# A change to a kernel

A Trainium2 kernel in Tile for eight cores. Each change is traced through the code before it is run; then its result is given, and at the end why.

## The inputs

From the reference program:

~~~python
kernel_name = 'mk_hybrid_d1_jaxref_r8_493cba'
~~~

The reference program's inputs, by name, type and shape, before any split over the cores:

~~~text
L0_attn_a_hidden_states: bfloat16 [4, 256, 512]
L0_attn_a_w_attn: bfloat16 [512, 1536]
L0_attn_a_b_attn: bfloat16 [1536]
L0_attn_a_w_proj: bfloat16 [512, 512]
L0_attn_a_b_proj: bfloat16 [512]
L0_attn_b_w_gate: bfloat16 [1376, 512]
L0_attn_b_w_up: bfloat16 [1376, 512]
L0_attn_b_w_down: bfloat16 [512, 1376]
L0_ffn_gate_w: bfloat16 [513, 3]
L0_ffn_gate_b: bfloat16 [3]
L0_ffn_w1: bfloat16 [3, 512, 512]
L0_ffn_b1: bfloat16 [3, 512]
L0_ffn_w2: bfloat16 [3, 512, 512]
L0_ffn_b2: bfloat16 [3, 512]
~~~

## The kernel

This version passes the check below. Parts that the changes do not touch are left out, as marked.

~~~python
import math
import ml_dtypes
import numpy as np
import concourse.bass as bass
import concourse.tile as tile
from concourse import mybir
from concourse.libnrt import PhysicalAddress
from concourse.replica_groups import get_dma_mask_from_physical, logical_to_physical_core_id
AF = mybir.ActivationFunctionType
ALU = mybir.AluOpType
AX = mybir.AxisListType
ET = mybir.EngineType
BF = mybir.dt.bfloat16
F32 = mybir.dt.float32
NEG = -1.0e30
ALLC = [list(range(8))]
SHARD = ("core_a", "core_b", "hbm")
I_FF = 1376
HALF = 688
# ... lines 20 to 25 stand in the diff
        "L0_attn_a_hidden_states": (("core_a", "core_b"), None, None),
        "L0_attn_b_w_gate": (SHARD, None),
        "L0_attn_b_w_up": (SHARD, None),
        "L0_attn_b_w_down": (SHARD, None),
    }
def _tables():
    bf = ml_dtypes.bfloat16
    mtab = np.zeros((2, 128, 384), np.float32)
    for p in range(2):
        r, q = np.meshgrid(np.arange(128), np.arange(64), indexing="ij")
        m = np.where(r <= 2 * q + p, 0.0, NEG)
        z = np.zeros_like(m)
        mtab[p] = np.concatenate([m, m, m, m, z, m], axis=1)
    eye = np.eye(128, dtype=np.float32)
    ident = np.concatenate([eye, eye], axis=1).astype(bf)
    kaux = np.zeros((128, 2, 256), np.float32)
    base = 2.0 ** (-(2.0 ** (-(math.log2(32) - 3))))
    slopes = (np.float32(base) ** np.arange(1, 33, dtype=np.float32)).astype(np.float32)
    s_hi = slopes.astype(bf).astype(np.float32)
    s_lo = (slopes - s_hi).astype(bf).astype(np.float32)
    f32 = np.zeros((128, 32), np.float32)
    for j in range(4):
        for e in range(2):
            a = 32 * j + (16 if e == 0 else 0)
            kaux[a : a + 2, e, :] = 1.0
            kaux[a + 2 : a + 4, e, :] = np.arange(256)
            for i in range(4):
                h = 8 * i + 2 * j + e
                f32[a + 2, 2 * i + e] = s_hi[h]
                f32[a + 3, 2 * i + e] = s_lo[h]
    own = (np.arange(128) % 32) < 16
    f32[:, 8] = own
# ... lines 58 to 66 stand in the diff
        per[c, :, 0] = tok >= 76
        per[c, :, 1] = tok < 76
        per[c, :, 4:6] = 1.0
        per[c, :, 6:9] = 1.0 if c % 2 == 0 else 0.0
    bsel = np.zeros((128, 512), np.float32)
    for c in range(4):
        bsel[c, c * 128 : (c + 1) * 128] = 1.0
    return mtab.astype(bf), ident, kaux.reshape(128, 512).astype(bf), f32, per, bsel.astype(bf)
def kernel(tc, ins, outs):
    nc = tc.nc
    v, s, t_, g = nc.vector, nc.scalar, nc.tensor, nc.gpsimd
    mtab, ident, kauxt, f32t, per, bselt = _tables()
    d_mtab = nc.inline_tensor(mtab, name="c_mtab")
    d_ident = nc.inline_tensor(ident, name="c_ident")
    d_kaux = nc.inline_tensor(kauxt, name="c_kaux")
    d_f32 = nc.inline_tensor(f32t, name="c_f32")
    d_per = nc.inline_tensor(per, name="c_per")
    d_bsel = nc.inline_tensor(bselt, name="c_bsel")
    x = ins["L0_attn_a_hidden_states"]
    out = outs[0]
    def mm(out, lhsT, rhs, start=False, stop=False, **kw):
        return t_.matmul(out, lhsT=lhsT, rhs=rhs, start=start, stop=stop, skip_group_check=True, **kw)
    with tc.sbuf_pool(name="sb", bufs=1) as sb, tc.sbuf_pool(name="wk", bufs=2) as wk, tc.psum_pool(
        name="ps", bufs=1
    ) as ps, tc.manual_schedule(engines={ET.PE, ET.Activation, ET.DVE, ET.Pool, ET.SP}):
        nps = [0]
        def bank(tag, shape=None, dt=F32):
            nps[0] += 1
            return ps.tile(shape or [128, 512], dt, tag="b%d" % tag, name="ps%d_%d" % (tag, nps[0]))
        def target(arm, rank):
            phys = logical_to_physical_core_id(arm.logical - arm.logical % 8 + rank, 0)
            pa = PhysicalAddress.from_phys(phys)
            return dict(pid=pa.pnc, routing_id=pa.rid), get_dma_mask_from_physical(int(arm), phys)
        def T(shape, nm, dt=F32, **kw):
            return sb.tile(shape, dt, name=nm, **kw)
        ones = T([128, 512], "ones", BF)
        g.memset(ones[:], 1.0)
        xa = T([128, 2, 512], "xa", BF)
        xs = x[0].rearrange("(t p) d -> t p d", p=128)
        wa = T([128, 4, 1536], "wa", BF, tag="wa")
        wav = ins["L0_attn_a_w_attn"].rearrange("(k p) f -> p k f", p=128)
        bar = T([1, 1536], "bar", BF)
        idt = T([128, 256], "idt", BF)
        I1 = idt[:, 0:128]
        kaux = T([128, 2, 256], "kaux", BF)
        f32s = T([128, 32], "f32s")
        nc.sync.dma_start(out=xa[:, 0, :], in_=xs[0])
        s.dma_start(out=xa[:, 1, :], in_=xs[1])
        nc.sync.dma_start(out=idt[:], in_=d_ident[:, :])
        s.dma_start(out=bar[:], in_=ins["L0_attn_a_b_attn"].rearrange("(o f) -> o f", o=1))
        nc.sync.dma_start(out=wa[:, :, 512:1024], in_=wav[:, :, 512:1024])
        s.dma_start(out=wa[:, :, 0:512], in_=wav[:, :, 0:512])
        nc.sync.dma_start(out=kaux[:], in_=d_kaux.rearrange("p (e f) -> p e f", e=2))
        s.dma_start(out=f32s[:], in_=d_f32[:, :])
        pid = nc.sync.partition_id()
        par = pid % 2
        xr = T([128, 512], "xr", BF)
        ctab = T([128, 384], "ctab", BF)
        pers = T([128, 16], "pers")
        nc.sync.dma_start(out=ctab[:], in_=d_mtab[bass.ds(par, 1)].rearrange("o p f -> (o p) f"))
        nc.sync.dma_start(out=wa[:, :, 1024:1536], in_=wav[:, :, 1024:1536])
        wgs = T([128, 2, 512], "wgs", BF)
        wus = T([128, 2, 512], "wus", BF)
        wds = T([64, I_FF], "wds", BF)
        nc.sync.dma_start(out=wgs[:, 0, :], in_=ins["L0_attn_b_w_gate"][0:128, :])
        nc.sync.dma_start(out=wgs[0:44, 1, :], in_=ins["L0_attn_b_w_gate"][128:172, :])
        nc.sync.dma_start(out=wus[:, 0, :], in_=ins["L0_attn_b_w_up"][0:128, :])
        nc.sync.dma_start(out=wus[0:44, 1, :], in_=ins["L0_attn_b_w_up"][128:172, :])
        nc.sync.dma_start(out=wds[:], in_=ins["L0_attn_b_w_down"][:, :])
        xv = x[0].rearrange("(i two) d -> two i d", two=2)
        nc.sync.dma_start(out=xr[:], in_=xv[bass.ds(par, 1)].rearrange("o i d -> (o i) d"))
        nc.sync.dma_start(out=pers[:], in_=d_per[bass.ds(pid, 1)].rearrange("o p f -> (o p) f"))
        wp = T([128, 4, 512], "wp", BF)
        bpr = T([1, 512], "bpr", BF)
        gw = T([128, 4, 3], "gw", BF)
        gwb = T([128, 6], "gwb", BF)
        b1 = T([128, 3, 128], "b1", BF)
        b2 = T([128, 3, 512], "b2", BF)
        bsel = T([128, 512], "bsel", BF)
        g.memset(b1[:], 0.0)
        g.memset(b2[:], 0.0)
# ... lines 148 to 156 left out
        nc.sync.dma_start(out=b2[0:1], in_=ins["L0_ffn_b2"].rearrange("(o e) f -> o e f", o=1))
# ... lines 158 to 166 left out
        mhalf = T([128, 1], "mhalf")
        g.memset(mhalf[:], -0.5)
        vs = T([128, 2, 32, 17], "vs", BF)
        cpad = T([128, 8, 128], "cpad", BF)
        P = T([128, 8, 4, 256], "P", BF)
        vpid = v.partition_id()
        vpar = vpid % 2
        def warm(ps_ap, n, src=None):
            for _ in range(n):
                mm(ps_ap, ones[:, 0:128], ones[:] if src is None else src, start=True, stop=True)
        def ln_stats(st, src, c):
            v.bn_stats(out=st[:, c, :], in_=src)
        def ln_finish(dst, src, st, n):
            mv = wk.tile([128, 2], F32, name="ln_mv")
            rs = wk.tile([128, 1], F32, name="ln_rs")
            v.bn_aggr(out=mv[:], in_=st[:, 0:n, :])
            v.tensor_scalar(out=mv[:, 1:2], in0=mv[:, 1:2], scalar1=1e-5, scalar2=None, op0=ALU.add)
            g.tensor_tensor(out=rs[:], in0=mv[:, 1:2], in1=mhalf[:], op=ALU.pow)
            v.tensor_scalar(out=dst, in0=src, scalar1=mv[:, 0:1], scalar2=rs[:, 0:1], op0=ALU.subtract, op1=ALU.mult)
        KB = [bank(0), bank(4)]
        QB = bank(7)
        WB = bank(3)
        scr = T([128, 2], "scr")
        s.activation(out=scr[0:1, 0:1], in_=onef[0:1, 0:1], func=AF.Exp)
        warm(WB[:], 8)
        xT = T([128, 4, 256], "xT", BF)
        xq = T([128, 4, 128], "xq", BF)
        xn = [wk.tile([128, 512], BF, name="xn") for t in range(2)]
        sts = [wk.tile([128, 2, 6], F32, name="ln_st") for t in range(2)]
        for t in range(2):
            ln_stats(sts[t], xa[:, t, :], 0)
        for t in range(2):
            ln_finish(xn[t][:], xa[:, t, :], sts[t], 1)
        g.memset(vs[:], 1.0)
        g.memset(cpad[:], 0.0)
        g.memset(P[:, :, :, 0:64], 0.0)
        for t in range(2):
            pt = bank(5 + t, [128, 4, 128], BF)
            for k in range(4):
                t_.transpose(pt[:, k, :], xn[t][:, k * 128 : (k + 1) * 128], I1)
            if t == 0:
                for c in range(4):
                    mm(KB[c // 2][:, (c % 2) * 256 : (c % 2) * 256 + 256], bar[0:1, 512 + c * 128 : 640 + c * 128], ones[0:1, 0:256], start=(c % 2 == 0))
            else:
                for c in range(4):
                    mm(QB[:, c * 128 : c * 128 + 128], bar[0:1, c * 128 : c * 128 + 128], ones[0:1, 0:128], start=(c == 0))
                warm(WB[:], 2)
            s.copy(out=xT[:, :, t * 128 : t * 128 + 128], in_=pt[:])
            v.tensor_copy(
                out=xq[:, :, t * 64 : t * 64 + 64].rearrange("p k (o i) -> p k o i", o=1),
                in_=xT[:, :, t * 128 : t * 128 + 128].rearrange("p k (i two) -> p k two i", two=2)[:, :, bass.ds(vpar, 1), :],
# ... lines 218 to 220 left out
        for c in range(4):
            for k in range(4):
                mm(KB[c // 2][:, (c % 2) * 256 : (c % 2) * 256 + 256], wa[:, k, 512 + c * 128 : 640 + c * 128], xT[:, k, :], stop=(k == 3))
        for c in range(4):
            for k in range(4):
                mm(QB[:, c * 128 : c * 128 + 128], wa[:, k, c * 128 : c * 128 + 128], xq[:, k, :], stop=(k == 3))
        def evac_k(c):
            for e in range(2):
                v.scalar_tensor_tensor(
                    out=kT[:, 4 * c + e : 4 * c + e + 3 : 2, :], in0=KB[c][:].rearrange("p (i f) -> p i f", i=2),
                    scalar=f32s[:, 8 + e : 9 + e], in1=kaux[:, e : e + 1, :].to_broadcast([128, 2, 256]), op0=ALU.mult, op1=ALU.add,
                )
        evac_k(0)
        for c in range(4):
            for e in range(2):
                s.activation(
                    out=qT[:, 2 * c + e, 0:128], in_=QB[:, c * 128 : c * 128 + 128], func=AF.Identity,
                    scale=f32s[:, 10 + e : 11 + e], bias=f32s[:, 2 * c + e : 2 * c + e + 1],
                )
            g.tensor_copy(out=qT[:, 2 * c, 128:192], in_=qT[:, 2 * c, 0:64])
        VB = [bank(5), bank(6)]
        for t in range(2):
            mm(VB[t][:], ones[0:1, 0:128], bar[0:1, 1024:1536], start=True)
            for k in range(4):
                mm(VB[t][:], xT[:, k, t * 128 : t * 128 + 128], wa[:, k, 1024:1536], stop=(k == 3))
        for t in range(2):
            s.copy(out=vs[:, t, :, 0:16], in_=VB[t][:].rearrange("p (h c) -> p h c", c=16))
        wpk = T([128, WP], "wpk", BF)
        wall = T([128, 8, WP], "wall", BF)
        def mlp_weights():
            v.memset(wpk[:, 1376 + 640 :], 0.0)
            for i, w in enumerate((wgs, wus)):
                pt = bank(5 + i, [128, 4, NR], BF)
                for k in range(4):
                    t_.transpose(pt[:, k, 0:128], w[:, 0, k * 128 : (k + 1) * 128], I1)
                    t_.transpose(pt[:, k, 128:172], w[0:44, 1, k * 128 : (k + 1) * 128], I1[0:44, 0:44])
                s.copy(out=wpk[:, i * HALF : (i + 1) * HALF], in_=pt[:].rearrange("p k f -> p (k f)"))
            pt = bank(7, [128, 11, 64], BF)
            for k in range(11):
                n = min(128, I_FF - k * 128)
                t_.transpose(pt[0:n, k, :], wds[:, k * 128 : k * 128 + n], I1[0:64, 0:64])
            s.copy(out=wpk[:, 1376 : 1376 + 640], in_=pt[:, 0:10].rearrange("p k f -> p (k f)"))
            s.copy(out=wpk[0:96, 1376 + 640 :], in_=pt[0:96, 10])
            with tc.collective(replica_groups=ALLC, shared_outs=[wall[:]], sems=1, stream="w") as cc:
                inc = cc.remote_dma_broadcast_einops(wall[:], wpk[:], remote_sem=cc.sems[0], repeat="R p f -> S p R f")
                cc.wait_inc(cc.sems[0], inc, acquire=[wall[:]])
# ... lines 267 to 273 left out
        def pass1(i):
            S = [bank(j) for j in range(4)]
            for j in range(4):
                b = S[j]
                mm(b[:, 256:384], MM, I1, start=True)
                mm(b[:, 0:128], ZM, I1)
                mm(b[:, 128:256], MZ, I1)
            for e in range(2):
                tl = 2 * i + e
                for j in range(4):
                    r = slice(32 * j, 32 * j + 32)
                    q0 = 64 if e == 0 else 0
                    mm(S[j][:, e * 128 : e * 128 + 128], qT[r, tl, q0 : q0 + 128], kT[r, tl, 0:128])
            for e in range(2):
                tl = 2 * i + e
                for j in range(4):
                    r = slice(32 * j, 32 * j + 32)
                    mm(S[j][64 * e : 64 * e + 64, 256:384], qT[r, tl, 64:128], kT[r, tl, 128:256], stop=True)
            for j in range(4):
                v.tensor_reduce(out=mx[:, i, j, :], in_=S[j][:, 0:384].rearrange("p (b f) -> p b f", b=3), axis=AX.X, op=ALU.max)
        def chain(i, fill=None):
# ... lines 295 to 302 left out
            v.tensor_scalar(out=chi, in0=m, scalar1=-1.0, scalar2=None, op0=ALU.mult)
            fill(1)
            v.scalar_tensor_tensor(out=clo, in0=m, scalar=-1.0, in1=chi, op0=ALU.mult, op1=ALU.subtract)
        def to_q2(i):
            pq = bank(6, [128, 2, 128])
            mm(pq[:], I1, qT[:, 2 * i : 2 * i + 2, 0:128], start=True)
            mm(pq[:, 0, :], cpad[:, 2 * i, :], idt[:, 64:192])
            mm(pq[:, 1, :], cpad[:, 2 * i + 1, :], I1, stop=True)
            s.copy(out=q2[:, i], in_=pq[:])
        def pass2(i, a):
            bs = [bank(4), bank(5)]
            for jj in range(2):
                mm(bs[jj][:, 0:384].rearrange("p (e f) -> p e f", e=2)[:, :, 0:128], I1, ctab[:, 0:256], start=True)
            for e in range(2):
                tl = 2 * i + e
                for jj in range(2):
                    r = slice(32 * (2 * a + jj), 32 * (2 * a + jj) + 32)
                    mm(bs[jj][:, e * 192 : e * 192 + 64], kT[r, tl, 128:256], q2[r, i, e, 64:128])
                for jj in range(2):
                    r = slice(32 * (2 * a + jj), 32 * (2 * a + jj) + 32)
                    mm(bs[jj][:, e * 192 + 64 : e * 192 + 192], kT[r, tl, 0:128], q2[r, i, e, :], stop=(e == 1))
            for jj in range(2):
                s.activation(
                    out=P[:, 2 * i : 2 * i + 2, 2 * a + jj, 64:256], in_=bs[jj][:, 0:384].rearrange("p (e f) -> p e f", e=2), func=AF.Exp
                )
        pos = {}
        def pv(i, a):
            if a == 0:
                pos[i] = bank(7, [128, 8, 17])
            po = pos[i]
            for jj in range(2):
                j = 2 * a + jj
                for e in range(2):
                    mm(po[:, 2 * j + e, :], P[:, 2 * i + e, j, 0:128], vsv[:, 1, i, j, e, :], start=(j == 0 and e == 0))
                    mm(po[:, 2 * j + e, :], P[:, 2 * i + e, j, 128:256], vsv[:, 0, i, j, e, :], stop=(j == 3 and e == 1))
        recs = {}
        def norm(i, part):
            if part == 0:
                recs[i] = wk.tile([128, 8, 1], F32, name="rec")
                v.reciprocal(out=recs[i][:], in_=pos[i][:, :, 16:17])
            else:
                v.tensor_tensor(
                    out=attn[:, i, :].rearrange("p (h c) -> p h c", c=16), in0=pos[i][:, :, 0:16],
                    in1=recs[i][:].to_broadcast([128, 8, 16]), op=ALU.mult,
                )
        def attn_T(i):
            pt = bank(6, [128, 128], BF)
            t_.transpose(pt[:], attn[:, i, :], I1)
            s.copy(out=aT[:, i, :], in_=pt[:])
        pass1(0)
        chain(0)
        evac_k(1)
        mlp_weights()
        pass1(1)
        chain(1)
        to_q2(0)
        pass2(0, 0)
        pass2(0, 1)
        pass1(2)
        pv(0, 0)
        to_q2(1)
        pass2(1, 0)
        pv(0, 1)
        chain(2, lambda k: norm(0, k))
        pass2(1, 1)
        pass1(3)
        pv(1, 0)
        to_q2(2)
        pass2(2, 0)
        pv(1, 1)
        chain(3, lambda k: norm(1, k))
        pass2(2, 1)
        pv(2, 0)
        to_q2(3)
        pass2(3, 0)
        pv(2, 1)
        norm(2, 0)
        norm(2, 1)
        pass2(3, 1)
        attn_T(0)
        attn_T(1)
        pp = [bank(0), bank(1)]
        for c in range(2):
            mm(pp[c][:, 0:256], ones[0:1, 0:128], bpr[:, 256 * c : 256 * c + 256], start=True)
        def proj(i, c):
            mm(pp[c][:, 0:256], aT[:, i, :], wp[:, i, 256 * c : 256 * c + 256], stop=(i == 3))
        proj(0, 0)
        proj(0, 1)
        pv(3, 0)
        attn_T(2)
        proj(1, 0)
        proj(1, 1)
        pv(3, 1)
        proj(2, 0)
        proj(2, 1)
        norm(3, 0)
        norm(3, 1)
        attn_T(3)
        s.activation(out=scr[0:1, 0:1], in_=onef[0:1, 0:1], func=AF.Erf)
        x1 = T([128, 512], "x1")
        st = wk.tile([128, 2, 6], F32, name="ln_st")
        for c in range(2):
            h = slice(256 * c, 256 * c + 256)
# ... lines 406 to 431 stand in the diff
            pl, snp, tot = D[:, 0:3], D[0:1, 4:9], D[:, 16:21]
            for k in range(4):
                mm(pl, hT[:, k, :], gw[:, k, :], start=(k == 0), stop=(k == 3))
# ... lines 435 to 447 stand in the diff
                    for c in range(2):
                        for f in range(4):
                            mm(poh[c][:, 0:256], act[e][:, f, :], w2[:, e, f, 256 * c : 256 * c + 256], stop=(f == 3))
# ... lines 451 to 457 stand in the diff
            with tc.collective(replica_groups=ALLC, shared_outs=[rcv[:]], sems=1, stream="r" + tag) as cc:
                for arm in tc.SwitchCoreId([ET.Pool], n=128):
# ... lines 460 to 627 stand in the diff
~~~

## The check

Each version is built for the chip and then run in the instruction-level simulator with its race detector on. The run must end, and the outputs must be finite and agree with the reference within bounds. A version can fail by a data race, a semaphore race, a deadlock, NaN or inf, wrong values, a read of memory that it has not written, or a refusal by the build. The simulator fills memory that was never written with NaN and refuses most reads of bytes that still belong to an earlier tile. Tile gives a tile its slot at its first write; tiles of one tag take their slots in the order in which the code first writes them, while other ready work may be reordered; a deadlock over slots is found when the kernel is built.

## Change 1, to the kernel above

~~~diff
--- before.py
+++ after.py
@@ -20,6 +20,7 @@
 NR = 172
 WP = 4 * NR + 4 * NR + 11 * 64
 NSTEP = 9
+ND = 896
 BIG = 1.0e18
 def input_shard_spec():
     return {
@@ -58,9 +59,8 @@
     f32[:, 9] = ~own
     f32[:, 10] = own / 16.0
     f32[:, 11] = (~own) / 16.0
-    f32[:, 12:15] = [2.0, 1.0, 0.0]
-    f32[:, 16:19] = [1.0, 0.0, 1.0]
-    f32[:, 20:23] = [1.0, 0.5, 1.0]
+    f32[:, 16:22] = np.array([1.0, 0.5, 1.0] * 2) / (1.0 + 1e-8)
+    f32[:, 22 : 23 + NSTEP] = 0.5 ** np.arange(NSTEP + 1) / I_FF
     per = np.zeros((8, 128, 16), np.float32)
     for c in range(8):
         tok = 2 * np.arange(128) + c % 2
@@ -406,26 +406,36 @@
             proj(3, c)
             v.tensor_tensor(out=x1[:, h], in0=pp[c][:, 0:256], in1=xr[:, h], op=ALU.add)
             ln_stats(st, x1[:, h], c)
-        def ln_T(src, st, n, tag):
+        def ln_T(src, st, n, tag, banks):
             hb = T([128, 512], "hb" + tag, BF)
-            ln_finish(hb[:], src, st, n)
             hT = T([128, 4, 128], "hT" + tag, BF)
-            pt = bank(6, [128, 4, 128], BF)
-            for k in range(4):
-                t_.transpose(pt[:, k, :], hb[:, k * 128 : (k + 1) * 128], I1)
-            s.copy(out=hT[:], in_=pt[:])
+            mv = wk.tile([128, 2], F32, name="ln_mv")
+            rs = wk.tile([128, 1], F32, name="ln_rs")
+            v.bn_aggr(out=mv[:], in_=st[:, 0:n, :])
+            v.tensor_scalar(out=mv[:, 1:2], in0=mv[:, 1:2], scalar1=1e-5, scalar2=None, op0=ALU.add)
+            g.tensor_tensor(out=rs[:], in0=mv[:, 1:2], in1=mhalf[:], op=ALU.pow)
+            for c in range(2):
+                h = slice(256 * c, 256 * c + 256)
+                v.tensor_scalar(out=hb[:, h], in0=src[:, h], scalar1=mv[:, 0:1], scalar2=rs[:, 0:1], op0=ALU.subtract, op1=ALU.mult)
+            for c in range(2):
+                pt = bank(banks[c], [128, 2, 128], BF)
+                for k in range(2):
+                    t_.transpose(pt[:, k, :], hb[:, (2 * c + k) * 128 : (2 * c + k + 1) * 128], I1)
+                if c == 0:
+                    s.copy(out=hT[:, 0:2, :], in_=pt[:])
+                else:
+                    v.tensor_copy(out=hT[:, 2:4, :], in_=pt[:])
             return hb, hT
         def moe(xin, st, n, xout, tag):
-            pre = [bank(e)[:] for e in range(3)]
-            po = [bank(3)[:], bank(4)[:]]
-            poh = [bank(5), bank(7)]
-            for e in range(3):
+            pre = {1: bank(0)[:], 2: bank(1)[:], 0: bank(2)[:]}
+            po = {1: bank(3)[:], 2: bank(4)[:]}
+            poh = [bank(5), None]
+            for e in (1, 2, 0):
                 mm(pre[e], b1[:, e, :], bsel[:], start=True)
-            for e in range(2):
+            for e in (1, 2):
                 mm(po[e], ones[:, 0:128], b2[:, e, :], start=True)
-            for c in range(2):
-                mm(poh[c][:, 0:256], ones[:, 0:128], b2[:, 2, 256 * c : 256 * c + 256], start=True)
-            hb, hT = ln_T(xin, st, n, tag)
+            mm(poh[0][:, 0:256], ones[:, 0:128], b2[:, 0, 0:256], start=True)
+            hb, hT = ln_T(xin, st, n, tag, (6, 7))
             ab = T([128, 1], "ab" + tag)
             v.tensor_reduce(out=ab[:], in_=hb[:], axis=AX.X, op=ALU.add, apply_absolute_value=True)
             D = bank(6)
@@ -435,13 +445,13 @@
             for k in range(4):
                 mm(snp[:, 2:5], hT[:, k, 0:1], gw[:, k, :], stop=(k == 3))
             mm(snp[:, 0:2], ab[:], pers[:, 0:2], stop=True)
-            def first(e):
-                for f in range(4):
+            def first(e, f0=0, f1=4):
+                for f in range(f0, f1):
                     for k in range(4):
                         mm(pre[e][:, f * 128 : f * 128 + 128], w1[:, e, k, f * 128 : (f + 1) * 128], hT[:, k, :], stop=(k == 3))
             act = [T([128, 4, 128], "act%d%s" % (e, tag), BF) for e in range(3)]
             def second(e):
-                if e < 2:
+                if e:
                     for f in range(4):
                         mm(po[e], act[e][:, f, :], w2[:, e, f, :], stop=(f == 3))
                 else:
@@ -451,7 +461,9 @@
             snd = T([1, 8], "snd" + tag)
             rcv = T([1, 8], "rcv" + tag)
             g.memset(snd[:], 0.0)
-            first(0)
+            L8 = T([128, 2, 8], "L8" + tag)
+            g.memset(L8[:], -3.0e38)
+            first(1)
             v.tensor_tensor(out=snd[0:1, 0:5], in0=snp, in1=pers[0:1, 4:9], op=ALU.mult)
             lg = T([128, 2, 3], "lg" + tag)
             v.tensor_tensor(out=lg[:, 0, :], in0=pl, in1=gwb[:, 3:6], op=ALU.add)
@@ -460,168 +472,178 @@
                     who, mask = target(arm, (arm.logical % 8) ^ 1)
                     cc.remote_dma(rcv[:], snd[:], remote_sem=cc.sems[0], dma_engine_mask=1, **who)
                 cc.wait_inc(cc.sems[0], 1, acquire=[rcv[:]])
-            s.activation(out=act[0][:], in_=pre[0].rearrange("p (f q) -> p f q", f=4), func=AF.Tanh)
-            first(1)
-            sg = wk.tile([128, 512], F32, name="sg")
-            s.activation(out=sg[:], in_=pre[1], func=AF.Erf, scale=math.sqrt(0.5))
-            v.scalar_tensor_tensor(out=act[1][:].rearrange("p f q -> p (f q)"), in0=sg[:], scalar=1.0, in1=pre[1], op0=ALU.add, op1=ALU.mult)
-            first(2)
-            sg = wk.tile([128, 512], F32, name="sg")
-            s.activation(out=sg[:], in_=pre[2], func=AF.Sigmoid)
-            v.tensor_tensor(out=act[2][:].rearrange("p f q -> p (f q)"), in0=sg[:], in1=pre[2], op=ALU.mult)
-            second(0)
             mm(tot, onesf[0:1, :], snd[0:1, 0:5])
+            first(2, 0, 2)
+            sg1 = wk.tile([128, 512], F32, name="sg")
+            s.activation(out=sg1[:], in_=pre[1], func=AF.Erf, scale=math.sqrt(0.5))
             mm(tot, onesf[0:1, :], rcv[0:1, 0:5], stop=True)
-            second(1)
-            second(2)
+            first(2, 2, 4)
             den = T([128, 1], "den" + tag)
+            gt = T([128, 3], "gt" + tag)
             v.tensor_scalar(out=den[:], in0=tot[:, 1:2], scalar1=180.0 / 76.0, scalar2=180.0 * 512 * 1e-8, op0=ALU.mult, op1=ALU.add)
             v.tensor_tensor(out=lg[:, 1, :], in0=tot[:, 2:5], in1=gwb[:, 3:6], op=ALU.add)
             v.reciprocal(out=den[:], in_=den[:])
-            gt = T([128, 3], "gt" + tag)
             v.tensor_scalar(out=gt[:], in0=gwb[:, 0:3], scalar1=tot[:, 0:1], scalar2=None, op0=ALU.mult)
-            L = T([128, 2, 3], "L" + tag)
+            v.scalar_tensor_tensor(out=act[1][:].rearrange("p f q -> p (f q)"), in0=sg1[:], scalar=1.0, in1=pre[1], op0=ALU.add, op1=ALU.mult)
             v.scalar_tensor_tensor(
-                out=L[:], in0=gt[:].rearrange("p (o e) -> p o e", o=1).to_broadcast([128, 2, 3]), scalar=den[:, 0:1], in1=lg[:], op0=ALU.mult, op1=ALU.add
+                out=L8[:, :, 0:3], in0=gt[:].rearrange("p (o e) -> p o e", o=1).to_broadcast([128, 2, 3]), scalar=den[:, 0:1], in1=lg[:], op0=ALU.mult, op1=ALU.add
             )
-            lo, l0 = L[:, 0, :], L[:, 1, :]
-            mnx = T([128, 2], "mnx" + tag)
+            sg2 = wk.tile([128, 512], F32, name="sg")
+            s.activation(out=sg2[:], in_=pre[2], func=AF.Sigmoid)
+            first(0)
+            poh[1] = bank(7)
+            mm(poh[1][:, 0:256], ones[:, 0:128], b2[:, 0, 256:512], start=True)
+            l0 = L8[:, 1, :]
             D3 = T([128, 3], "D3" + tag)
             W = T([128, 3], "W" + tag)
-            M01 = T([128, 2], "M" + tag)
-            dl = T([128, 2], "dl" + tag)
-            s0 = T([128, 3], "s0" + tag)
-            s1 = T([128, 3], "s1" + tag)
-            sv = T([128, 2], "sv" + tag)
-            dn = T([128, 1], "dn" + tag)
+            s01 = T([128, 2, 3], "s01" + tag)
+            df = T([128, 3], "df" + tag)
+            g.tensor_scalar(out=D3[:, 0:2], in0=l0[:, 1:3], scalar1=l0[:, 0:1], scalar2=None, op0=ALU.is_le)
+            g.tensor_scalar(out=D3[:, 2:3], in0=l0[:, 2:3], scalar1=l0[:, 1:2], scalar2=None, op0=ALU.is_le)
+            g.tensor_tensor(out=W[:, 0:1], in0=D3[:, 0:1], in1=D3[:, 1:2], op=ALU.add)
+            g.tensor_scalar(out=W[:, 1:2], in0=D3[:, 2:3], scalar1=D3[:, 0:1], scalar2=1.0, op0=ALU.subtract, op1=ALU.add)
+            g.tensor_scalar(out=W[:, 2:3], in0=D3[:, 2:3], scalar1=D3[:, 1:2], scalar2=-1.0, op0=ALU.add, op1=ALU.mult)
+            g.tensor_scalar(out=W[:, 2:3], in0=W[:, 2:3], scalar1=2.0, scalar2=None, op0=ALU.add)
+            for r in range(2):
+                g.tensor_scalar(out=s01[:, r, :], in0=W[:], scalar1=2.0 - r, scalar2=None, op0=ALU.is_equal)
+            g.tensor_tensor(out=s01[:], in0=s01[:], in1=f32s[:, 16:22].rearrange("p (r e) -> p r e", r=2), op=ALU.mult)
+            g.tensor_tensor(out=df[:], in0=s01[:, 0, :], in1=s01[:, 1, :], op=ALU.subtract)
+            m8 = T([128, 8], "m8" + tag)
+            sv = T([128, 1], "sv" + tag)
             C = T([128, 3], "C" + tag)
-            C0 = T([128, 3], "C0" + tag)
-            v.tensor_tensor(out=mnx[:, 0:1], in0=lo[:, 0:1], in1=lo[:, 1:2], op=ALU.max)
-            v.tensor_tensor(out=mnx[:, 1:2], in0=lo[:, 0:1], in1=lo[:, 1:2], op=ALU.min)
-            v.tensor_tensor(out=D3[:, 0:2], in0=l0[:, 0:1].to_broadcast([128, 2]), in1=l0[:, 1:3], op=ALU.is_ge)
-            v.tensor_tensor(out=D3[:, 2:3], in0=l0[:, 1:2], in1=l0[:, 2:3], op=ALU.is_ge)
-            v.tensor_scalar(out=M01[:, 1:2], in0=lo[:, 2:3], scalar1=mnx[:, 0:1], scalar2=mnx[:, 1:2], op0=ALU.min, op1=ALU.max)
-            v.tensor_tensor(out=M01[:, 0:1], in0=mnx[:, 0:1], in1=lo[:, 2:3], op=ALU.max)
-            v.tensor_tensor(out=W[:, 0:1], in0=D3[:, 0:1], in1=D3[:, 1:2], op=ALU.add)
-            v.tensor_tensor(out=W[:, 1:2], in0=D3[:, 2:3], in1=D3[:, 0:1], op=ALU.subtract)
-            v.tensor_tensor(out=W[:, 2:3], in0=D3[:, 1:2], in1=D3[:, 2:3], op=ALU.add)
-            v.tensor_tensor(out=dl[:, 0:1], in0=M01[:, 0:1], in1=M01[:, 1:2], op=ALU.subtract)
-            v.tensor_tensor(out=dl[:, 1:2], in0=M01[:, 1:2], in1=M01[:, 0:1], op=ALU.subtract)
-            s.activation(out=sv[:], in_=dl[:], func=AF.Sigmoid)
-            v.tensor_tensor(out=s0[:], in0=W[:], in1=f32s[:, 12:15], op=ALU.is_equal)
-            v.tensor_tensor(out=s1[:], in0=W[:], in1=f32s[:, 16:19], op=ALU.is_equal)
-            v.tensor_tensor(out=s0[:], in0=s0[:], in1=f32s[:, 20:23], op=ALU.mult)
-            v.tensor_tensor(out=s1[:], in0=s1[:], in1=f32s[:, 20:23], op=ALU.mult)
-            v.scalar_tensor_tensor(out=dn[:], in0=sv[:, 0:1], scalar=1e-8, in1=sv[:, 1:2], op0=ALU.add, op1=ALU.add)
-            v.tensor_scalar(out=C0[:], in0=s0[:], scalar1=sv[:, 0:1], scalar2=None, op0=ALU.mult)
-            v.reciprocal(out=dn[:], in_=dn[:])
-            v.scalar_tensor_tensor(out=C0[:], in0=s1[:], scalar=sv[:, 1:2], in1=C0[:], op0=ALU.mult, op1=ALU.add)
-            v.tensor_scalar(out=C[:], in0=C0[:], scalar1=dn[:, 0:1], scalar2=None, op0=ALU.mult)
+            v.max(out=m8[:], in_=L8[:, 0, :])
+            v.tensor_tensor(out=act[2][:].rearrange("p f q -> p (f q)"), in0=sg2[:], in1=pre[2], op=ALU.mult)
+            s.activation(out=act[0][:], in_=pre[0].rearrange("p (f q) -> p f q", f=4), func=AF.Tanh)
+            s.activation(out=sv[:], in_=m8[:, 1:2], func=AF.Sigmoid, scale=-1.0, bias=m8[:, 0:1])
+            second(1)
+            second(2)
+            second(0)
+            v.scalar_tensor_tensor(out=C[:], in0=df[:], scalar=sv[:, 0:1], in1=s01[:, 1, :], op0=ALU.mult, op1=ALU.add)
             acc = xin
-            for e in range(3):
-                dst = xout if e == 2 else wk.tile([128, 512], F32, name="acc")[:]
-                if e < 2:
-                    v.scalar_tensor_tensor(out=dst, in0=po[e], scalar=C[:, e : e + 1], in1=acc, op0=ALU.mult, op1=ALU.add)
-                    acc = dst
-                else:
-                    st2 = wk.tile([128, 2, 6], F32, name="ln_st")
-                    for c in range(2):
-                        h = slice(256 * c, 256 * c + 256)
-                        v.scalar_tensor_tensor(out=dst[:, h], in0=poh[c][:, 0:256], scalar=C[:, e : e + 1], in1=acc[:, h], op0=ALU.mult, op1=ALU.add)
-                        if tag == "a":
-                            ln_stats(st2, dst[:, h], c)
+            for e in (1, 2):
+                dst = wk.tile([128, 512], F32, name="acc")[:]
+                v.scalar_tensor_tensor(out=dst, in0=po[e], scalar=C[:, e : e + 1], in1=acc, op0=ALU.mult, op1=ALU.add)
+                acc = dst
+            st2 = wk.tile([128, 2, 6], F32, name="ln_st")
+            for c in range(2):
+                h = slice(256 * c, 256 * c + 256)
+                o = xout[c] if tag == "b" else xout[:, h]
+                v.scalar_tensor_tensor(out=o, in0=poh[c][:, 0:256], scalar=C[:, 0:1], in1=acc[:, h], op0=ALU.mult, op1=ALU.add)
+                if tag == "a":
+                    ln_stats(st2, o, c)
+            if tag == "a":
+                wb = bank(3)
+                warm(wb[:], 6)
+                wb = bank(5)
+                warm(wb[:], 6)
             return st2
         g.tensor_scalar(out=b2[0:1, 1, :], in0=b2[0:1, 1, :], scalar1=2.0, scalar2=None, op0=ALU.mult)
         x2 = T([128, 512], "x2")
+        wb = bank(3)
+        warm(wb[:], 7)
         st = moe(x1[:], st, 2, x2[:], "a")
-        hb, hT = ln_T(x2[:], st, 2, "g")
+        hb, hT = ln_T(x2[:], st, 2, "g", (6, 7))
         s_ = T([128, I_FF], "s_")
         sa = T([128, I_FF], "sa", BF)
-        su = T([128, I_FF], "su")
-        mus = T([128, 4], "mus")
-        gb = [bank(n)[:] for n in range(4)]
-        ub = [bank(4)[:], bank(5)[:], bank(7)[:]]
+        su = T([128, I_FF], "su", BF)
+        mus = T([128, 5], "mus")
+        chunks = ((0, 2), (2, 4), (4, 6), (6, 7), (7, 8))
+        for n, (c0, c1) in enumerate(chunks):
+            c = slice(c0 * NR, c1 * NR)
+            w = (c1 - c0) * NR
+            gbk = bank(n)[:]
+            for k in range(4):
+                mm(gbk[:, 0:w], hT[:, k, :], wall[:, c0:c1, k * NR : (k + 1) * NR], start=(k == 0), stop=(k == 3))
+            sg = wk.tile([128, 344], F32, name="sgg", bufs=3)
+            s.activation(out=sg[:, 0:w], in_=gbk[:, 0:w], func=AF.Sigmoid)
+            v.tensor_tensor(out=s_[:, c], in0=gbk[:, 0:w], in1=sg[:, 0:w], op=ALU.mult)
+            s.activation(out=sa[:, c], in_=s_[:, c], func=AF.Abs, scale=BIG, accum_out=mus[:, n : n + 1])
+        ub = [bank(n)[:] for n in (5, 6, 7, 0)]
+        def up(n):
+            for k in range(4):
+                mm(ub[n][:, 0:344], hT[:, k, :], wall[:, 2 * n : 2 * n + 2, HALF + k * NR : HALF + (k + 1) * NR], start=(k == 0), stop=(k == 3))
+        def su_(n):
+            c = slice(n * 344, n * 344 + 344)
+            v.tensor_tensor(out=su[:, c], in0=ub[n][:, 0:344], in1=s_[:, c], op=ALU.mult)
         for n in range(4):
-            c = slice(n * 344, n * 344 + 344)
-            for k in range(4):
-                mm(gb[n][:, 0:344], hT[:, k, :], wall[:, 2 * n : 2 * n + 2, k * NR : (k + 1) * NR], start=(k == 0), stop=(k == 3))
-            sg = wk.tile([128, 344], F32, name="sgg")
-            s.activation(out=sg[:], in_=gb[n][:, 0:344], func=AF.Sigmoid)
-            v.tensor_tensor(out=s_[:, c], in0=gb[n][:, 0:344], in1=sg[:], op=ALU.mult)
-            s.activation(out=sa[:, c], in_=s_[:, c], func=AF.Abs, scale=BIG, accum_out=mus[:, n : n + 1])
-        ub.append(bank(6)[:])
-        for n in range(4):
-            c = slice(n * 344, n * 344 + 344)
-            for k in range(4):
-                mm(ub[n][:, 0:344], hT[:, k, :], wall[:, 2 * n : 2 * n + 2, HALF + k * NR : HALF + (k + 1) * NR], start=(k == 0), stop=(k == 3))
-            if n < 2:
-                v.tensor_tensor(out=su[:, c], in0=ub[n][:, 0:344], in1=s_[:, c], op=ALU.mult)
+            up(n)
+        su_(0)
         th = T([128, NSTEP + 1], "th")
         mu = T([128, 1], "mu")
+        stp = T([128, NSTEP + 1], "stp")
         v.tensor_reduce(out=mu[:], in_=mus[:], axis=AX.X, op=ALU.add)
-        v.tensor_scalar(out=th[:, 0:1], in0=mu[:], scalar1=1.0 / I_FF, scalar2=None, op0=ALU.mult)
-        stp = T([128, NSTEP + 1], "stp")
-        for n in range(NSTEP + 1):
-            g.tensor_scalar(out=stp[:, n : n + 1], in0=th[:, 0:1], scalar1=0.5**n, scalar2=None, op0=ALU.mult)
-        ex = T([128, NSTEP], "ex")
+        v.tensor_scalar(out=stp[:], in0=f32s[:, 22 : 23 + NSTEP], scalar1=mu[:, 0:1], scalar2=None, op0=ALU.mult)
+        bs_ = T([128, NSTEP], "bs_")
+        thn = stp[:, 0:1]
         for n in range(NSTEP):
             cD = wk.tile([128, 1], F32, name="cD")
             cA = wk.tile([128, 1], F32, name="cA")
-            jD = wk.tile([128, HALF], BF, name="jD")
-            jA = wk.tile([128, HALF], BF, name="jA")
-            s.activation(out=jA[:], in_=sa[:, HALF:], func=AF.Sigmoid, scale=-1.0, bias=th[:, n : n + 1], accum_out=cA[:])
-            v.tensor_scalar(out=jD[:], in0=sa[:, 0:HALF], scalar1=th[:, n : n + 1], scalar2=None, op0=ALU.is_ge, op1=ALU.add, accum_out=cD[:])
+            jD = wk.tile([128, ND], BF, name="jD")
+            jA = wk.tile([128, I_FF - ND], BF, name="jA")
+            g.tensor_tensor(out=bs_[:, n : n + 1], in0=thn, in1=stp[:, n + 1 : n + 2], op=ALU.subtract)
+            s.activation(out=jA[:], in_=sa[:, ND:], func=AF.Sigmoid, scale=-1.0, bias=thn, accum_out=cA[:])
+            v.tensor_scalar(out=jD[:], in0=sa[:, 0:ND], scalar1=thn, scalar2=None, op0=ALU.is_ge, op1=ALU.add, accum_out=cD[:])
             bt = wk.tile([128, 1], F32, name="bt")
-            v.tensor_scalar(out=bt[:], in0=cD[:], scalar1=cA[:, 0:1], scalar2=stp[:, n : n + 1], op0=ALU.is_ge, op1=ALU.mult)
-            v.scalar_tensor_tensor(out=th[:, n + 1 : n + 2], in0=bt[:], scalar=stp[:, n + 1 : n + 2], in1=th[:, n : n + 1], op0=ALU.subtract, op1=ALU.add)
-            g.tensor_tensor(out=ex[:, n : n + 1], in0=cD[:], in1=cA[:], op=ALU.subtract)
+            if n < 3:
+                su_(n + 1)
+            v.scalar_tensor_tensor(out=bt[:], in0=cD[:], scalar=float(HALF - ND), in1=cA[:], op0=ALU.add, op1=ALU.is_ge)
+            v.scalar_tensor_tensor(out=th[:, n : n + 1], in0=bt[:], scalar=stp[:, n : n + 1], in1=bs_[:, n : n + 1], op0=ALU.mult, op1=ALU.add)
+            thn = th[:, n : n + 1]
             if n >= 4:
                 if n == 4:
-                    wb = bank(0)
+                    wb = bank(1)
                 warm(wb[:], 4, jD[:, 0:512])
-            if n in (0, 1):
-                c = slice((n + 2) * 344, (n + 3) * 344)
-                v.tensor_tensor(out=su[:, c], in0=ub[n + 2][:, 0:344], in1=s_[:, c], op=ALU.mult)
-        thf = th[:, NSTEP : NSTEP + 1]
         a_ = T([128, I_FF], "a_", BF)
         aT2 = T([128, 11, 128], "aT2", BF)
         pd = [bank(3), bank(4)]
+        x3 = T([128, 512], "x3")
+        st = wk.tile([128, 2, 6], F32, name="ln_st")
         groups = ((0, 4), (4, 8), (8, 11))
         for gi, (k0, k1) in enumerate(groups):
             c = slice(k0 * 128, min(k1 * 128, I_FF))
-            v.scalar_tensor_tensor(out=a_[:, c], in0=sa[:, c], scalar=thf, in1=su[:, c], op0=ALU.is_ge, op1=ALU.mult)
+            v.scalar_tensor_tensor(out=a_[:, c], in0=sa[:, c], scalar=thn, in1=su[:, c], op0=ALU.is_ge, op1=ALU.mult)
         for gi, (k0, k1) in enumerate(groups):
             pt = bank((6, 5, 7)[gi], [128, 4, 128], BF)
             for k in range(k0, k1):
                 n = min(128, I_FF - k * 128)
                 t_.transpose(pt[0:n, k - k0, :], a_[:, k * 128 : k * 128 + n], I1)
-            if gi < 2:
+            if gi == 0:
                 s.copy(out=aT2[:, k0:k1, :], in_=pt[:])
+            elif gi == 1:
+                v.tensor_copy(out=aT2[:, k0:k1, :], in_=pt[:])
             else:
                 s.copy(out=aT2[:, 8:10, :], in_=pt[:, 0:2, :])
                 s.copy(out=aT2[0:96, 10, :], in_=pt[0:96, 2, :])
-        x3 = T([128, 512], "x3")
-        st = wk.tile([128, 2, 6], F32, name="ln_st")
+        for gi, (k0, k1) in enumerate(groups):
+            for c in range(2):
+                for k in range(k0, k1):
+                    n = min(128, I_FF - k * 128)
+                    mm(pd[c][:, 0:256], aT2[0:n, k, :], wall[0:n, 4 * c : 4 * c + 4, 1376 + k * 64 : 1376 + (k + 1) * 64], start=(k == 0), stop=(k == 10))
         for c in range(2):
             h = slice(256 * c, 256 * c + 256)
-            for k in range(11):
-                n = min(128, I_FF - k * 128)
-                mm(pd[c][:, 0:256], aT2[0:n, k, :], wall[0:n, 4 * c : 4 * c + 4, 1376 + k * 64 : 1376 + (k + 1) * 64], start=(k == 0), stop=(k == 10))
             v.tensor_tensor(out=x3[:, h], in0=pd[c][:, 0:256], in1=x2[:, h], op=ALU.add)
             ln_stats(st, x3[:, h], c)
-        x4 = T([128, 512], "x4", BF)
-        moe(x3[:], st, 2, x4[:], "b")
-        every = P[:].rearrange("p a b c -> p (a b c)")[:, 0:4096].rearrange("p (r f) -> p r f", r=8)
-        with tc.collective(replica_groups=ALLC, shared_outs=[every], sems=1, stream="o") as cc:
+        wb = bank(3)
+        warm(wb[:], 3)
+        wb = bank(4)
+        warm(wb[:], 3)
+        x4 = [T([128, 256], "x4%d" % c, BF) for c in range(2)]
+        every = [T([128, 8, 256], "every%d" % c, BF) for c in range(2)]
+        moe(x3[:], st, 2, [x4[0][:], x4[1][:]], "b")
+        with tc.collective(replica_groups=ALLC, shared_outs=[every[0][:], every[1][:]], sems=2, stream="o") as cc:
             for arm in tc.SwitchCoreId([ET.Pool], n=128):
                 rank = arm.logical % 8
                 who, mask = target(arm, 0)
-                cc.remote_dma(every[:, rank, :], x4[:], remote_sem=cc.sems[0], dma_engine_mask=mask, **who)
+                for c in range(2):
+                    cc.remote_dma(every[c][:, rank, :], x4[c][:], remote_sem=cc.sems[c], dma_engine_mask=mask, **who)
                 if rank == 0:
                     total = 0
                     for r in range(8):
                         src = logical_to_physical_core_id(arm.logical - rank + r, 0)
                         total += bin(get_dma_mask_from_physical(src, int(arm))).count("1")
-                    cc.wait_inc(cc.sems[0], total, acquire=[every])
+                    for c in range(2):
+                        cc.wait_inc(cc.sems[c], total, acquire=[every[c][:]])
         ov = out.rearrange("b (i two) d -> i b two d", two=2)
-        nc.sync.dma_start(out=ov, in_=every.rearrange("p (b two) d -> p b two d", two=2))
+        for c, q in enumerate((nc.sync, s)):
+            for two in range(2):
+                q.dma_start(out=ov[:, :, two, 256 * c : 256 * c + 256], in_=every[c][:, two : 8 : 2, :])
~~~

### Trace

1. Inventory, in diff order.
- Constants: `ND = 896`. `f32[:, 16:22]` and `f32[:, 22:32]` replace columns 12:15, 16:19 and 20:23.
- `ln_T` takes `banks`; it normalises in two column halves and evacuates two [128, 2, 128] PSUM tiles.
- `moe`: expert order 1, 2, 0. Banks 0, 1, 2 hold `pre`, 3 and 4 `po`, 5 and later 7 `poh`, 6 `D`. Routing moves to Pool with `L8`, `m8`, `s01`, `df`.
- Warm-ups on tags b3, b5, b1, b4.
- Gate: five chunks on banks 0 to 4, `mus` [128, 5], `sgg` bufs=3. Up: banks 5, 6, 7, 0. `su` becomes bf16.
- Bisection: split 896/480, new `stp` and `bs_`.
- Down projection loops reordered; group 1 is evacuated by VectorE.
- Output: `x4` and `every` become two tiles each, two semaphores, four final DMAs. `every` no longer views `P`.

2. Constant table. `22 : 23 + NSTEP` is 22:32, ten columns, and `NSTEP + 1` = 10 values; the width is 32. Column 16:22 receives six values. Every printed use of 12:15 and 20:23 is removed. The values fit.

3. PSUM order in the first `moe`. Does bank 7 get two live tiles? `ln_T` writes its second `pt` on 7 and VectorE empties it in `v.tensor_copy(out=hT[:, 2:4, :], ...)`. `poh[1] = bank(7)` is taken after `first(0)`, whose matmuls already read all of `hT`. `D` on 6 likewise follows the `s.copy` of the first `pt`. The end warm on b3 waits for the read of `po[1]`, the one on b5 for the read of `poh[0]`; both reads depend only on earlier instructions. No cycle.

4. Accumulation bits in `D`. `pl` starts with `start=(k == 0)` on 128 partitions, which the Trainium skill (PSUM page) says clears the bits of the whole bank in the written quadrants. `snp` and `tot` use other columns without start, so the first write overwrites and later ones add. `first(2, 0, 2)` between the two `tot` matmuls touches bank 1 only.

5. Routing arithmetic. Old `W1 = D3[2] - D3[0]` was compared with 1 and 0; new `W1` adds 1 and is compared with 2 and 1. Old `W2 = D3[1] + D3[2]` was compared with 0 and 1; new is 2 minus that sum, compared with 2 and 1. `W0` is unchanged. `df * sv + s01[1]` equals `s0*sv + s1*(1-sv)`, and `sv` = sigmoid(m0 - m1) through `scale=-1.0, bias=m8[:, 0:1]`. Is `L8` fully written before `v.max`? `g.memset(L8[:], -3.0e38)` covers 3:8 and the VectorE write covers 0:3. Pool reads only SBUF here.

6. Experts. `second(0)` takes the else branch, writing `poh[0]` and `poh[1]` with `w2[:, 0]`; their biases are `b2[:, 0, ...]`. `C[:, 0:1]` scales them, and `C[:, 1:2]`, `C[:, 2:3]` scale `po`. Consistent. `sg1` and `sg2` fill the two `sg` slots.

7. Gate and up. Chunks cover blocks 0-2, 2-4, 4-6, 6-7, 7-8: widths 344, 344, 344, 172, 172, sum 1376. `mus` gets columns 0 to 4. `ub[3]` on bank 0 waits for chunk 0's two readers. `su_(0)` runs before the loop and trips 0, 1, 2 run `su_(1)` to `su_(3)`; `a_` reads `su` after trip 8. All 1376 columns are written.

8. Bisection. The count at or above the threshold is `cD + (480 - cA)`, compared with 688, so `cD - 208 >= cA`; `HALF - ND` = -208. The new threshold is `bt*stp[n] + (thn - stp[n+1])`, the old formula. Trip 0 reads `stp[:, 0:1]`, trip 4 `th[:, 3:4]`, trip 8 writes `th[:, 8:9]` and reads `stp[:, 9:10]`. `bank(1)` at trip 4 follows the readers of gate chunk 1. `jD[:, 0:512]` lies inside 896.

9. Down projection. Banks 6, 5, 7 were `ub[1]`, `ub[0]`, `ub[2]`, all read by `su_` before. The two `pd` groups interleave but sit in banks 3 and 4, so neither start clears the other.

10. Semaphores of the output. Each sender issues one DMA per half with the same `mask`, on `sems[0]` and `sems[1]`. The receiver waits for `total` on each, the same count the single DMA gave before. Each sem has its own stream of increments.

11. Who writes `every` before its first read? All senders use `target(arm, 0)`, so remote data lands on rank 0 only, and the waits stand under `if rank == 0`. The final loop `q.dma_start(out=ov[...], in_=every[c][:, two : 8 : 2, :])` stands outside the switch, so ranks 1 to 7 run it too. Before the change `every` was columns 0:4096 of `P`, fully written on every rank: `g.memset(P[:, :, :, 0:64], 0.0)` and the Exp into `64:256`. Now `every0` and `every1` are fresh `sb` tiles with their own names, and no printed line writes them on ranks 1 to 7.

12. Could anything close this? `shared_outs` declares the tiles, but puts no bytes there. `rcv` and `wall` are also fresh, yet every rank receives into them. The kernel elsewhere fills bytes only a DMA reads: `v.memset(wpk[:, 1376 + 640 :], 0.0)` and `g.memset(snd[:], 0.0)`. No such fill exists for `every`. Whether the check looks at ranks other than 0 is not shown, but the read itself is of unwritten SBUF.

13. Shapes of the last DMAs: `ov[:, :, two, ...]` is [128, 4, 256] and `every[c][:, two:8:2, :]` is the same, with r = 2b + two. Legal.

14. Weighing. The arithmetic, banks, slots and semaphore counts hold. The one open fault is certain on every schedule: seven ranks DMA out 8 KiB per partition that nobody wrote there. The forecast is a read of never-written memory; the remaining doubt is whether outputs of ranks other than 0, and a plain DMA of such bytes, are held against the kernel.

Verdict before the run: it reads memory that it has not written, or goes out of bounds (chance of passing: 38 in 100).

### Result

The version read memory that it had not written, or went out of bounds.

~~~text
concourse.bass_interp.WorkerFailure: Worker process crashed during simulation: 2 (exit code 1), 4 (exit code 1), 5 (exit code 1), 6 (exit code 1), 7 (exit code 1), 8 (exit code 1)
Worker 2 raised RuntimeError: Attempt to read data for sbuf tensor every0_1338 (id: 154) accessed memory that's uninitialized
(The other workers' errors are in this exception's `raised`, and on stderr.)
~~~

## Trying a fix

Step 11 found it: `every0_1338` in worker 2's message is `every[0]`, read by the final DMAs and written on no rank but 0. Both tiles need bytes on every rank before the collective; filling them at their declaration does that and keeps the split output.

~~~diff
--- before.py
+++ after.py
@@ -630,4 +630,6 @@
         x4 = [T([128, 256], "x4%d" % c, BF) for c in range(2)]
         every = [T([128, 8, 256], "every%d" % c, BF) for c in range(2)]
+        for c in range(2):
+            g.memset(every[c][:], 0.0)
         moe(x3[:], st, 2, [x4[0][:], x4[1][:]], "b")
         with tc.collective(replica_groups=ALLC, shared_outs=[every[0][:], every[1][:]], sems=2, stream="o") as cc:
~~~

Each memset covers all 8 by 256 columns on every rank, so neither final read meets unwritten bytes. No tile is added, so space is unchanged. The new risk is rank 0, where peers' data must land after the zeros; the old `every` also had local writes through `P` before its collective and passed. Two semaphores and the changed arithmetic, which the crash kept from being compared, may still hide a fault. Chance of passing: 85 in 100.

The patched version passed the check.

The run confirms that the zeros close the read and that nothing else fails in the check; it was not run on a chip. The patch cures the fault and keeps the whole change, at the price of two Pool memsets on all cores. "Both tiles need bytes on every rank before the collective" is too wide: rank 0's bytes arrive through the collective, and the others need theirs before the stores. "neither final read" covers four DMAs, two per tile.

## Why change 1 failed

The rule is the check's: a plain DMA may not read never-written SBUF, on any core. Before the change the landing area was a view of `P`, which every core had written itself, so a core that received nothing still had bytes to store. On a chip the read would likely copy leftover bytes to unused outputs (not run).

The trace in hindsight. The forecast was right. Step 11 decided it, by setting `target(arm, 0)` against stores outside the switch; step 12 tested for another writer and found none. The inventory in step 1 is loose: the instructions that give `D3`, `W`, `s01` and `df` run on Pool, but `L8` gets its logits, `m8` its maxima and `C` its weights from VectorE instructions. "seven ranks" in step 14 follows from the code, while the message lists six workers; no printed line says why. Step 14's doubt about a plain DMA is settled: the read alone is refused. The earlier kernel stored bytes of `P` on the ranks that receive nothing, the patched version stores zeros, and both passed, so the other ranks' results are not held to the reference. Step 10 took the mask counts from the old code without deriving them; the patched version keeps those lines and passed.

To carry over. When a receive buffer stops being a view of a tile that every core had written and becomes a fresh tile, check each core that reads it after the join, not only the core that receives.
